# A change to a kernel

A Trainium2 kernel in raw Bass. Each change is traced through the code before it is run; then its result is given, and at the end why.

## The inputs

From the reference program:

~~~python
kernel_name = 'mk_gnn_resnorm_d2_gnn_r32_2594b8'
~~~

The reference program's inputs, by name, type and shape:

~~~text
x: float32 [3125, 16]
src: int32 [103125]
dst: int32 [103125]
edge_attr_13: float32 [103125, 13]
L0_gnn_W1: float32 [16, 16]
L0_gnn_b1: float32 [16]
L0_gnn_W2: float32 [16, 16]
L0_gnn_b2: float32 [16]
L1_gnn_fnet_w1: float32 [13, 32]
L1_gnn_fnet_b1: float32 [32]
L1_gnn_fnet_w2: float32 [32, 256]
L1_gnn_fnet_b2: float32 [256]
L1_gnn_gru_w_ih: float32 [48, 16]
L1_gnn_gru_w_hh: float32 [48, 16]
L1_gnn_gru_b_ih: float32 [48]
L1_gnn_gru_b_hh: float32 [48]
~~~

## The kernel

This version passes the check below. Parts that the changes do not touch are left out, as marked.

~~~python
import concourse.bass as bass
from concourse import mybir
from contextlib import ExitStack
NODES, FEAT, EDGES, EDGE_FEAT, HIDDEN = 3125, 16, 103125, 13, 32
P = 128
NT = 25
ALL = 816
PADS = ALL * P - EDGES
FAR = NODES + -(-PADS // P)
ECH = 12
ECHUNKS = ALL // ECH
SUB = 3
# ... lines 13 to 15 left out
CH = 14
# ... lines 17 to 21 left out
PE_MAX = CH - min(POOL_T)
POOL_MAX = max(POOL_T)
PAIRS = (PE_MAX + 1) // 2
KEYS, LOWS = 2, 13
EC = PE_MAX * P
WIN = 6
# ... lines 28 to 33 left out
GATES = 3 * FEAT
# ... lines 35 to 37 left out
TW = CH // 2 * QW
# ... lines 39 to 41 left out
GROUP = 8
DEG, GCN1, GCN2, GRU1, GRU2 = range(5)
EARLY = 20
EARLY_CHUNKS = CHUNKS - 5
HALVES = ((0, 2 * GROUP), (2 * GROUP, NT))
def gnn_kernel(nc, x_in, xg_in, src_in, src_flat, dst_in, first_in, edge_t, w1_in, b1_in, gw1_in, gb1_in, gw2_in, gb2_in,
               w2_in, b2_in, w2_pair, b2_pair, fold_in, wih_in, whh_in, bih_in, gate_bias_in, ident_in, iota_in, wide_in, twice_h, twice_l, slot_in, keys_in, out):
    f32, i32, bf16, f16 = mybir.dt.float32, mybir.dt.int32, mybir.dt.bfloat16, mybir.dt.float16
    ALU, ACT, AX = mybir.AluOpType, mybir.ActivationFunctionType, mybir.AxisListType
    ds = bass.ds
    ctx = ExitStack()
    with ctx:
        def sb(name, shape, dt=f32):
            return ctx.enter_context(nc.sbuf_tensor(name, shape, dt))
        def sem(name):
            return ctx.enter_context(nc.semaphore(name))
# ... lines 58 to 60 left out
        def carve(floats, parts=P):
            at = taken[0]
# ... lines 63 to 81 left out
        x1 = carve(NT * FEAT).rearrange("p (t f) -> p t f", f=FEAT)
# ... lines 83 to 94 left out
        rings = sb("rings", [P, 5 * ALL + GROUP * FEAT + P])
        hot_h = [rings[:, s * HOT_H:(s + 1) * HOT_H].bitcast(bf16).rearrange("p (j h e) -> p j h e", h=P, e=2) for s in range(2)]
        hot_l = [rings[:, 2 * HOT_H + s * HOT_L:2 * HOT_H + (s + 1) * HOT_L].bitcast(bf16)
                 .rearrange("p (j m e) -> p j m e", m=LS * WIN, e=2) for s in range(2)]
        dst_f, src_f, l_f, rel_f, base_f = (rings[:, k * ALL:(k + 1) * ALL] for k in range(5))
        gw1_blocks = rings[:, 5 * ALL:5 * ALL + GROUP * FEAT]
        slot_matrix = rings[0:CH + 1, 5 * ALL + GROUP * FEAT:5 * ALL + GROUP * FEAT + P]
        key_f, key_p = rings[:, 0:ALL], rings[:, ALL:2 * ALL]
        whh_blocks = rings[:, ALL:ALL + GROUP * GATES]
        wih_blocks = rings[:, ALL + GROUP * GATES:ALL + 2 * GROUP * GATES]
        assert 2 * GROUP * GATES <= ALL
        at = 2 * ALL
        low_f = rings[:, at:at + ALL // 2].bitcast(bf16)
        key_f16 = rings[:, at + ALL // 2:at + ALL].bitcast(f16)
        at += ALL
        x0, z = (rings[:, at + k * NT * FEAT:at + (k + 1) * NT * FEAT].rearrange("p (t f) -> p t f", f=FEAT) for k in range(2))
# ... lines 111 to 120 stand in the diff
        key_ln = sb("key_ln", [P, ALL], bf16)
        rel = sb("rel", [P, ALL], bf16)
        carry_key = sb("carry_key", [P, SUBS], bf16)
        edges_sb = [sb(f"edges_sb{s}", [MLP_ROWS, 2 * P]) for s in range(2)]
        w1_blocks = sb("w1_blocks", [MLP_ROWS, MLP_T * HIDDEN])
# ... lines 126 to 132 stand in the diff
        gw2_blocks = sb("gw2_blocks", [P, GROUP * FEAT])
        gb = [sb("gb1", [P, FEAT]), sb("gb2", [P, FEAT])]
        bih = sb("bih", [P, GATES])
# ... lines 136 to 148 left out
        dinv = sb("dinv", [P, NT, 1])
# ... lines 150 to 156 left out
        psum = [ctx.enter_context(nc.psum_tensor(f"psum{i}", [128, 1024], f32)) for i in range(4)]
        bank = [psum[i // 2][:, (i % 2) * 512:(i % 2) * 512 + 512] for i in range(8)]
        adj_sum = [bank[u][:, 0:LS * W].rearrange("p (l n) -> p l n", n=W) for u in range(PER)]
        mlp_bank, base_bank, xw_bank, count_bank = bank[4:6], bank[4:6], bank[6], bank[7]
        sum_bank, slot_bank, place_bank, pick_bank = bank[0], bank[2], bank[3], bank[4:8] + bank[1:2]
# ... lines 162 to 178 left out
        fast_step = sem("fast_step")
# ... lines 180 to 188 left out
        hidden_stored = [sem(f"hidden_stored{s}") for s in range(2)]
        xw_done = sem("xw_done")
        x0_in = sem("x0_in")
        flat_in = sem("flat_in")
        whh_in_place = sem("whh_in_place")
# ... lines 194 to 196 left out
        parts_ready = sem("parts_ready")
        gcn_parts_ready = sem("gcn_parts_ready")
# ... lines 199 to 204 stand in the diff
        gates_kept = sem("gates_kept")
        gather_turn = sem("gather_turn")
        load_turn = sem("load_turn")
        gathered = [[sem(f"gathered{g}_{s}") for s in range(4)] for g in range(2)]
# ... lines 209 to 242 left out
        table_half = sem("table_half")
        table_ready = sem("table_ready")
        table_stored = sem("table_stored")
# ... lines 246 to 256 left out
        out_ready = sem("out_ready")
        out_stored = sem("out_stored")
        N_CONSTS = 17
        SORTED = "the general path is taken unless the nodes of every sub-chunk lie in order and within its columns"
# ... lines 261 to 267 stand in the diff
                step(c, c % 2, c % 4, c // 4 + 1)
            with nc.Fori(0, CHUNKS // 4 - 2, engines=[eng.engine], hint_back_edge=True) as i:
# ... lines 270 to 273 left out
        def steps_of_two(eng, step):
            for c in range(2):
                step(c, c, 1)
            with nc.Fori(0, ECHUNKS // 2 - 2, engines=[eng.engine], hint_back_edge=True) as i:
                for k in range(2, 4):
                    step(i * 2 + k, k % 2, i + 2)
            for c in range(ECHUNKS - 2, ECHUNKS):
# ... lines 281 to 292 left out
        def _(sp):
# ... lines 294 to 296 left out
            loads = [(ident[:, :], ident_in), (iota[:, :], iota_in), (iota_h[:, :], twice_h), (iota_l[:, :], twice_l),
                     (slot_matrix, slot_in), (turned[:, :], xg_in), (gw1_blocks, gw1_in), (keys[:, :], keys_in),
# ... lines 299 to 303 left out
            for to, what in loads:
                sp.dma_start(to, what).then_inc(consts_in, 16)
# ... lines 306 to 311 left out
            def store_hidden(c, s):
                sp.wait_ge(hidden_ready, c + 1)
                sp.sem_inc(load_turn, 1)
                sp.dma_start(hidden_dram[:, ds(c * EW, EW)], fresh[s]).then_inc(hidden_stored[s], 16)
# ... lines 316 to 325 left out
            store_hidden(ECHUNKS - 1, 1)
            def load_keys(g, c, r):
# ... lines 328 to 331 left out
                sp.dma_start(key_row[r][:, 0:w], keys_flat[:, ds(c * (CH * P) + POOL_T[r] * P, w)].to_broadcast([P, w])
# ... lines 333 to 338 left out
            def turn_nodes(g, t0, t1, done):
                for t in range(t0, t1):
                    at = t % GROUP * FEAT
                    sp.dma_start(turned[at:at + FEAT, t // GROUP * P:(t // GROUP + 1) * P], acc[:, t * P:(t + 1) * P]).then_inc(done, 16)
            for k in range(GCN1, GRU2 + 1):
                g = k - GRU1
                if k == GRU1:
                    with sp.If(general < 1):
                        sp.wait_ge(gcn_done, 2 * len(GCN_BANKS))
                        for c in range(2):
                            load_keys(0, c, c)
# ... lines 350 to 355 stand in the diff
                    sp.dma_start(x0.rearrange("p t f -> p (t f)"), x_in).then_inc(x0_in, 16)
                    with sp.If(general < 1):
# ... lines 358 to 361 left out
                        sp.wait_ge(keys_stored, 16)
                    sp.nop()
# ... lines 364 to 371 stand in the diff
                            if within(c, 2):
                                load_keys(g, c + 2, (r + 2) % 4)
# ... lines 374 to 392 left out
                    sp.nop()
                    sp.wait_ge(node_free, g + 1)
                    turn_nodes(g, EARLY, NT, late_turned)
            sp.wait_ge(table_stored, 64)
            for h, (t0, t1) in enumerate(HALVES):
                sp.wait_ge(out_ready, h + 1)
                sp.dma_start(out[:, t0 * FEAT:t1 * FEAT], z[:, t0:t1, :].rearrange("p t f -> p (t f)")).then_inc(out_stored, 16)
            sp.wait_ge(out_stored, 16 * len(HALVES))
        @block.gpsimd
        def _(pool):
            pool.wait_ge(flag_ready, 1)
            general = pool.value_load(flag_i[0:1, 0:1], min_val=0, max_val=1)
            for ph in range(GCN1, GRU2 + 1):
                g = ph - GRU1
                pool.wait_ge(table_stored, 16 * ph)
# ... lines 408 to 427 left out
                pool.nop()
        @block.scalar
        def _(act):
            act.wait_ge(flag_ready, 1)
            general = act.value_load(flag_i[0:1, 0:1], min_val=0, max_val=1)
            def keep_adjacency(c, s, m):
                _, first = nc.values_load_multi_w_load_instructions(
                    offs[32:33, ds(c * PER, PER)], engines=[act.engine], min_val=0, max_val=AC - W,
                    skip_runtime_bounds_check_because=SORTED)
                for u in range(PER):
                    act.wait_ge(adj_summed, c * PER + (u + 1))
                    if later(c, 1) or u > 0:
# ... lines 440 to 448 stand in the diff
                if g == 0:
                    act.wait_ge(window_ready, c + 1)
                nc.scalar.activation(window[s], window_all[:, ds(c * SLOTS, SLOTS)], ACT.Copy).then_inc(window_copied, 1)
# ... lines 452 to 454 left out
                nc.scalar.activation(window_shows, window[s], ACT.Copy).then_inc(window_shown, 1)
            def copy_sums(g, c, s):
# ... lines 457 to 459 left out
                nc.scalar.activation(sums_sb[s], sum_bank[:, 0:TW + SLOTS], ACT.Copy).then_inc(sums_copied, 1)
            def copy_msg(g, c, s):
# ... lines 462 to 464 left out
                nc.scalar.activation(msg_sb[s][:, 0:HALF], slot_bank[:, 0:HALF], ACT.Copy).then_inc(msg_copied, 1)
            def copy_slots(g, c, s):
# ... lines 467 to 469 left out
                nc.scalar.activation(slots_sb[s], place_bank[:, 0:FEAT], ACT.Copy).then_inc(slots_copied, 1)
            def make_near_hot(g, c, s, r, n):
# ... lines 472 to 475 left out
                nc.scalar.activation(key_far[0][:, 0:w], key_row[r][:, 0:w], ACT.Abs, bias=keys[:, 0:1], scale=-1.0).then_inc(key_near_made, 1)
# ... lines 477 to 480 left out
                nc.scalar.activation(key_far[1][:, 0:w], key_row[r][:, 0:w], ACT.Abs, bias=keys[:, 1:2], scale=-1.0).then_inc(key_far_made, 1)
            def make_far_hot(g, c, s, r):
                w = (CH - POOL_T[r]) * P
                act.wait_ge(key_far_made, c + (1 + g * CHUNKS))
                nc.scalar.activation(key_hot[s][:, EC:EC + w], key_far[1][:, 0:w], ACT.Relu, bias=ones[:, 0:1], scale=-1.0).then_inc(key_hot_ready, 1)
# ... lines 486 to 491 left out
            for ph in range(DEG, GRU2 + 1):
                g = ph - GRU1
                with act.If(general < 1):
                    if ph == DEG:
                        steps_of_two(act, keep_adjacency)
                    elif ph >= GRU1:
# ... lines 498 to 506 left out
                        def step(c, s, r, n):
# ... lines 508 to 515 left out
                            elif g == 0:
# ... lines 517 to 526 left out
                with act.Else():
                    if ph >= GRU1:
                        keep_turned(2 + g)
                        keep_gates(g)
                        with act.Fori(0, TILES) as t:
                            act.wait_ge(g_transposed, t + (2 + g * TILES))
                            nc.scalar.activation(g_hidden_t, bank[7][0:HIDDEN, 256:256 + P], ACT.Copy).then_inc(g_hidden_ready, 1)
                act.nop()
                if ph == GCN1:
                    keep_turned(1)
                if ph >= GRU1:
                    for h, (t0, t1) in enumerate(HALVES):
                        act.wait_ge(rz_in, 2 * g + h + 1)
                        nc.scalar.activation(gate_i[:, t0:t1, 0:32], gate_i[:, t0:t1, 0:32], ACT.Sigmoid).then_inc(rz_out, 1)
# ... lines 541 to 548 stand in the diff
        def _(dve):
            chained = [0, 0, 0]
            def link(ins):
                chained[0] += 1
                ins.then_inc(v_step, 1)
                dve.wait_ge(v_step, chained[0])
            def link_fast(ins):
                chained[1] += 1
                ins.then_inc(fast_step, 1)
                dve.wait_ge(fast_step, chained[1])
            def link_general(ins):
                chained[2] += 1
                ins.then_inc(general_step, 1)
                dve.wait_ge(general_step, chained[2])
# ... lines 563 to 576 left out
            def over_128(to, what, link):
                link(nc.vector.tensor_scalar(to, what, -63.5, 1.0 / P, ALU.add, ALU.mult))
# ... lines 579 to 585 left out
            half = ALL // 2
# ... lines 587 to 624 left out
            nc.vector.tensor_reduce(stat[:, 0, :], worst[:, :], AX.X, ALU.max).then_inc(flags_sum, 1)
# ... lines 626 to 628 left out
            dve.nop().then_inc(flag_ready, 1)
# ... lines 630 to 652 left out
            def relu_hidden(c, s, m):
                dve.wait_ge(mlp_done, c + 1)
                if later(c, 2):
                    dve.wait_ge(hidden_stored[s], m * 16 - 16)
# ... lines 657 to 663 left out
            def add_placed(g, c, s, first):
# ... lines 665 to 668 left out
                nc.vector.tensor_tensor(nodes, nodes, place_bank[0:FEAT, SPAN:2 * SPAN], ALU.add).then_inc(added, 1)
            def make_lows(c):
                of = low_f[:, ds(c * CH, 2 * CH)].rearrange("p (c j o) -> p c j o", j=CH, o=1)[:, :, CH - PE_MAX:CH, :]
                nc.vector.tensor_tensor(low_hot[:, ds(c * PE_MAX, 2 * PE_MAX), 0:LOWS].rearrange("p (c j) b -> p c j b", c=2),
                                        of.to_broadcast([P, 2, PE_MAX, LOWS]),
                                        iota[:, 0:LOWS].rearrange("p (c o b) -> p c o b", c=1, o=1).to_broadcast([P, 2, PE_MAX, LOWS]),
                                        ALU.is_equal).then_inc(low_ready, 2)
            def make_windows(c):
                of = rel[:, ds(c * CH, 2 * CH)].rearrange("p (j o) -> p j o", o=1)
                nc.vector.tensor_tensor(window_all[:, ds(c * SLOTS, 2 * SLOTS)].rearrange("p (j n) -> p j n", n=WIN), of.to_broadcast([P, 2 * CH, WIN]),
                                        iota[:, 0:WIN].rearrange("p (o n) -> p o n", o=1).to_broadcast([P, 2 * CH, WIN]),
                                        ALU.is_equal).then_inc(window_ready, 2)
            def pick_low(g, c, s, r):
# ... lines 682 to 688 left out
                for j in range(0, mine, 2):
# ... lines 690 to 692 left out
                    nc.vector.tensor_tensor(
                        picked[:, j:j + m, :, :], pick_bank[j // 2][:, 0:m * LOWS * FEAT].rearrange("p (j b f) -> p j f b", j=m, f=FEAT),
                        low.rearrange("p j (o b) -> p j o b", o=1).to_broadcast([P, m, FEAT, LOWS]), ALU.mult
                    ).then_inc(picked_low, pair_count(r, j))
                dve.wait_ge(picked_low, pairs_until(g, c) + PAIRS)
                nc.vector.tensor_reduce(xsrc[r][:, POOL_T[r]:CH, :], picked[:, 0:mine, :, :], AX.X, ALU.add).then_inc(xsrc_ready, 1)
            def split(of, to, left, link):
                link(nc.vector.tensor_copy(to(0), of))
                link(nc.vector.tensor_tensor(left, of, to(0), ALU.subtract))
# ... lines 702 to 708 stand in the diff
                    dve.wait_ge(placed, c + (g * CHUNKS - 1))
                nc.vector.tensor_scalar(place[s], iota[:, 0:SPAN], slot_node[:, ds(c, 1)], None,
                                        ALU.is_equal).then_inc(place_ready, 1)
            def widen(g, c, s, r, n):
# ... lines 713 to 717 left out
                nc.vector.tensor_tensor(
                    xwin[s].rearrange("p (j n i) -> p j n i", n=WIN, i=FEAT),
                    xsrc[r].rearrange("p j (o i) -> p j o i", o=1).to_broadcast([P, CH, WIN, FEAT]),
                    window_shows.rearrange("p (j n o) -> p j n o", n=WIN, o=1).to_broadcast([P, CH, WIN, FEAT]),
# ... lines 722 to 728 stand in the diff
                link(nc.vector.tensor_scalar(mean, mean, 1.0 / FEAT, None, ALU.mult))
                link(nc.vector.tensor_tensor(rows_y, rows_y, mean.to_broadcast([P, n, FEAT]), ALU.subtract))
# ... lines 731 to 740 stand in the diff
                return nc.vector.tensor_tensor(gate_i[:, t0:t1, :], bank[4 + k][:, 0:(t1 - t0) * GATES].rearrange("p (t g) -> p t g", g=GATES),
                                               inv_deg[:, t0:t1, :].to_broadcast([P, t1 - t0, GATES]), ALU.mult)
            def open_gates(t0, t1):
                gates = gate_i[:, t0:t1, :]
                nc.vector.tensor_tensor(gates[:, :, 0:32], gates[:, :, 0:32], gate_h[:, t0:t1, 0:32], ALU.add).then_inc(rz_in, 1)
                link(nc.vector.tensor_tensor(gates[:, :, 32:48], gates[:, :, 32:48], over_nodes(bih[:, 32:48], t1 - t0), ALU.add))
            def new_values(t0, t1, turn):
                new = gate_n[:, t0:t1, 0:16]
                dve.wait_ge(rz_out, turn)
                link(nc.vector.tensor_tensor(new, gate_i[:, t0:t1, 0:16], gate_h[:, t0:t1, 32:48], ALU.mult))
                nc.vector.tensor_tensor(new, new, gate_i[:, t0:t1, 32:48], ALU.add).then_inc(n_in, 1)
            def blend(to, t0, t1, turn):
                rows_y, new = y[:, t0:t1, :], gate_n[:, t0:t1, 0:16]
                dve.wait_ge(n_out, turn)
                link(nc.vector.tensor_tensor(rows_y, table[:, t0:t1, :], new, ALU.subtract))
                link(nc.vector.tensor_tensor(rows_y, rows_y, gate_i[:, t0:t1, 16:32], ALU.mult))
                link(nc.vector.tensor_tensor(to[:, t0:t1, :], rows_y, new, ALU.add))
            def general_tiles(ph):
                g = ph - GRU1
                with dve.Fori(0, TILES) as t:
                    dve.wait_ge(g_blocks, t + (1 + ph * TILES))
                    if ph > DEG:
                        nc.vector.tensor_copy(g_idx, gidx[:, ds(t, 1)]).then_inc(g_idx_ready, 1)
                    for b in range(BLOCKS):
                        last = nc.vector.tensor_scalar(wide[:, b * BLK:(b + 1) * BLK], block_iota, float(b * BLK),
                                                       dst_f[:, ds(t, 1)], ALU.add, ALU.is_equal)
                    last.then_inc(g_wide_ready, 1)
                    if ph > DEG:
                        dve.wait_ge(g_gathered[ph], t * 16 + 16)
                    if ph >= GRU1:
                        dve.wait_ge(g_weights, t + (1 + g * TILES))
                        nc.vector.tensor_tensor(g_prod, bank[7][:, 0:FEAT * FEAT].rearrange("p (i o) -> p i o", o=FEAT),
                                                g_x.rearrange("p (i o) -> p i o", o=1).to_broadcast([P, FEAT, FEAT]),
                                                ALU.mult).then_inc(g_prod_ready, 1)
                        dve.wait_ge(g_prod_ready, t + (2 + g * TILES))
                        nc.vector.tensor_reduce(g_msg, g_prod.rearrange("p i o -> p o i"), AX.X, ALU.add).then_inc(g_msg_ready, 1)
                    dve.wait_ge(g_blocks, t + (2 + ph * TILES))
                    dve.wait_ge(g_added, t + (1 + ph * TILES))
                    for b in range(BLOCKS):
                        part = acc[:, b * BLK:(b + 1) * BLK]
                        last = nc.vector.tensor_tensor(part, part, bank[b][0:FEAT, 0:BLK], ALU.add)
                    last.then_inc(g_added, 1)
                dve.wait_ge(g_added, 1 + (ph + 1) * TILES)
# ... lines 784 to 792 stand in the diff
                    if ph == DEG:
                        steps_of_two(dve, edge_step)
                        relu_hidden(ECHUNKS - 1, 1, ECHUNKS // 2)
                        dve.wait_ge(adj_kept, SUBS)
                        nc.vector.memset(adj[:, :, FAR:AC], 0.0).then_inc(tail_zero, 1)
# ... lines 798 to 804 stand in the diff
                            over_128(key_p, key_f, link_fast)
                            link_fast(nc.vector.scalar_tensor_tensor(key_f, key_p, -float(P), key_f, ALU.mult, ALU.add))
                            link_fast(nc.vector.tensor_scalar(key_p, key_p, float(LOWS), float(P), ALU.is_ge, ALU.mult))
                            nc.vector.tensor_tensor(key_f16, key_f, key_p, ALU.add).then_inc(keys_made, 1)
                            dve.wait_ge(sources_in, 16)
                            link_fast(nc.vector.tensor_copy(key_p, key_p.bitcast(i32)))
                            over_128(key_f, key_p, link_fast)
                            link_fast(nc.vector.tensor_scalar(key_p, key_f, float(LOWS), float(LOWS), ALU.is_ge, ALU.mult))
# ... lines 813 to 821 stand in the diff
                                add_placed(g, c - 3, 1 - s, window_first(c - 3))
                            widen(g, c, s, r, n)
# ... lines 824 to 840 left out
                        link_fast(take_gates(g, 0))
                        add_placed(g, CHUNKS - 2, 0, firsts[1])
                        link_fast(take_gates(g, 1))
                        add_placed(g, CHUNKS - 1, 1, firsts[2])
                        dve.wait_ge(added, (g + 1) * CHUNKS)
                        dve.nop().then_inc(node_free, 1)
# ... lines 847 to 852 stand in the diff
                    dve.nop().then_inc(node_free if ph >= GRU1 else g_node_free, 1)
                    if ph >= GRU1:
                        link_general(take_gates(g, 0))
                        link_general(take_gates(g, 1))
                    if ph == DEG:
                        dve.wait_ge(counted, 1)
                        link_general(nc.vector.tensor_copy(count[:, :, :], count_bank[:, 0:NT * FEAT].rearrange("p (t f) -> p t f", f=FEAT)[:, :, 0:1]))
# ... lines 860 to 865 stand in the diff
                    nc.vector.tensor_scalar(var[:, :, :], count[:, :, :], 1.0, None, ALU.add).then_inc(sqrt_in, 1)
                    dve.wait_ge(sqrt_out, 1)
                    link(nc.vector.reciprocal(dinv[:, :, :], var[:, :, :]))
                    link(nc.vector.reciprocal(inv_deg[:, :, :], stat[:, :, :]))
# ... lines 870 to 897 stand in the diff
                    link(take_gates(g, 2))
                    link(take_gates(g, 3))
                    open_gates(*back)
                    if ph == GRU1:
                        dve.wait_ge(table_stored, 16 * ph)
# ... lines 903 to 921 stand in the diff
            pe.wait_ge(dst_ready, 1)
            half = ALL // 2
            for b in range(2):
                last = mm(base_bank[b][:, 0:half], ones[0:1, :], dst_f[0:1, b * half:(b + 1) * half], start=True, stop=True)
            last.then_inc(bases_ready, 1)
            pe.wait_ge(consts_in, 16 * (N_CONSTS + 1))
            mm(xw_bank[:, NT * FEAT:NT * FEAT + CHUNKS], slot_matrix, first_f[:, :], start=True, stop=True)
            def by_groups(to, weights, width):
                for k, (t0, t1) in enumerate(GROUPS):
                    n = (t1 - t0) * FEAT
                    last = mm(to(k, (t1 - t0) * width), turned[0:n, k * P:(k + 1) * P], weights[0:n, 0:(t1 - t0) * width],
                              start=True, stop=True)
                return last
# ... lines 935 to 952 stand in the diff
                for k, (t0, t1) in enumerate(GROUPS):
                    n, w = (t1 - t0) * FEAT, (t1 - t0) * GATES
                    b, c0 = HIDDEN_GATES[k]
                    mm(bank[b][:, c0:c0 + w], ones[0:2, :], gate_bias[:, 0:w], start=True, stop=False)
                    last = mm(bank[b][:, c0:c0 + w], turned[0:n, k * P:(k + 1) * P], whh_blocks[0:n, 0:w], start=False, stop=True)
                last.then_inc(gates_done, 1)
            def node_gates(k):
                t0, t1 = GROUPS[k]
                n, w = (t1 - t0) * FEAT, (t1 - t0) * GATES
                mm(bank[4 + k][:, 0:w], turned[0:n, k * P:(k + 1) * P], wih_blocks[0:n, 0:w], start=True, stop=True).then_inc(node_sums, 1)
            GW = GROUP * FEAT
            by_groups(lambda k, w: xw_bank[:, k * GW:k * GW + w], gw1_blocks, FEAT).then_inc(xw_done, 1)
            pe.wait_ge(flags_sum, 1)
            mm(bank[7][0:1, 256:257], stat[:, 0, :], ones[:, 0:1], start=True, stop=True).then_inc(flags_sum, 1)
# ... lines 967 to 970 left out
            def edge_mlp(c, s, h):
                last = mm(mlp_bank[s][:, h * MLP_T * HIDDEN:(h + 1) * MLP_T * HIDDEN], edges_sb[s][:, h * P:(h + 1) * P],
# ... lines 973 to 981 left out
            def adjacency(c, s, m):
                _, at = nc.values_load_multi_w_load_instructions(
# ... lines 984 to 986 left out
                for u in range(PER):
# ... lines 988 to 995 left out
                    for j in range(SUB):
                        tile = u * SUB + j
                        to = adj_sum[u][:, :, 0:WIN] if j == 0 else adj_sum[u][:, :, ds(at[u * 2 + j - 1], WIN)]
# ... lines 999 to 1003 left out
            def convolve(ph):
                pe.wait_ge(gcn_parts_ready, ph)
                for b, t0, t1 in GCN_BANKS:
                    for t in range(t0, t1):
                        at = (t - t0) * 3 * FEAT
# ... lines 1009 to 1012 left out
            def pick(g, c, s, r):
                pe.wait_ge(key_hot_ready, c + (1 + g * CHUNKS))
                for j in range(CH - POOL_T[r]):
                    if j % 2 == 0 and later(c, 1):
                        pe.wait_ge(picked_low, pairs_until(g, c) + (j // 2 + 1 - PAIRS))
                    at = (j % 2) * LOWS * FEAT
# ... lines 1019 to 1025 left out
            def window_sums(g, c, s, r, n):
# ... lines 1027 to 1040 left out
                for j in range(0, CH, 2):
                    q, at = j // 2 % 4, TW + j * WIN
# ... lines 1043 to 1068 left out
            def place_slots(g, c, s):
# ... lines 1070 to 1073 left out
                mm(place_bank[0:FEAT, SPAN:2 * SPAN], slots_sb[s], place[s], start=True, stop=True).then_inc(placed, 1)
            def general_tiles(ph):
                g = ph - GRU1
                with pe.Fori(0, TILES) as t:
                    if ph >= GRU1:
                        pe.wait_ge(g_prod_ready, t + (1 + g * TILES))
                        pe.wait_ge(g_hidden_in[g], t * 16 + 16)
                        mm(bank[7][0:HIDDEN, 256:256 + P], g_hidden, ident[:, :], start=True, stop=True).then_inc(g_transposed, 1)
                        pe.wait_ge(g_hidden_ready, t + (1 + g * TILES))
                        weights = bank[7][:, 0:FEAT * FEAT]
                        mm(weights, g_hidden_t, w2row, start=True, stop=False).then_inc(g_weights_begun, 1)
                        pe.wait_ge(g_weights_begun, t + (1 + g * TILES))
                        mm(weights, ones[0:1, :], b2row, start=False, stop=True).then_inc(g_weights, 1)
# ... lines 1087 to 1089 left out
                    what = ones[:, 0:FEAT] if ph == DEG else g_x if ph <= GCN2 else g_msg
# ... lines 1091 to 1095 left out
            for ph in range(DEG, GRU2 + 1):
# ... lines 1097 to 1099 left out
                with pe.If(general < 1):
# ... lines 1101 to 1108 left out
                    else:
# ... lines 1110 to 1119 left out
                        pe.wait_ge(parts_ready, g + 1)
# ... lines 1121 to 1134 left out
                with pe.Else():
                    if ph == DEG:
                        steps_of_two(pe, edges_alone)
                        pe.wait_ge(hidden_ready, ECHUNKS)
                    if ph >= GRU1:
# ... lines 1140 to 1142 left out
                    if ph >= GRU1:
# ... lines 1144 to 1146 left out
                    if ph < GRU1:
                        pe.wait_ge(g_node_free, ph + 1)
                        for t in range(NT):
                            last = mm(bank[7][:, t * FEAT:(t + 1) * FEAT], acc[:, t * P:(t + 1) * P], ident[0:FEAT, 0:FEAT],
                                      start=True, stop=True)
# ... lines 1152 to 1161 stand in the diff
                    node_gates(3)
def kernel(**inputs):
# ... lines 1164 to 1168 left out
    def turned(name, shape):
# ... lines 1170 to 1193 left out
    gate_bias = np.concatenate([flat("L1_gnn_gru_b_hh", (1, GATES)), flat("L1_gnn_gru_b_ih", (1, GATES))])
# ... lines 1195 to 1229 left out
~~~

## The check

Each version is built for the chip and then run in the instruction-level simulator with its race detector on. The run must end, and the outputs must be finite and agree with the reference within bounds. A version can fail by a data race, a semaphore race, a deadlock, NaN or inf, wrong values, a read of memory that it has not written, or a refusal by the build. The simulator fills memory that was never written with NaN and refuses most reads of bytes that still belong to an earlier tile.

## Change 1, to the kernel above

~~~diff
--- before.py
+++ after.py
@@ -111,10 +111,9 @@
         at += 2 * NT * FEAT
         table = rings[:, at:at + NT * FEAT].rearrange("p (t f) -> p t f", f=FEAT)
         at += NT * FEAT
-        parts_all = rings[:, at:at + 3 * NT * FEAT // 2].bitcast(bf16)
+        gcn_parts = rings[:, at:at + 3 * NT * FEAT // 2].bitcast(bf16).rearrange("p (t k f) -> p t k f", k=3, f=FEAT)
+        gate_bias = rings[0:2, at:at + GROUP * GATES]
         assert max(at + 3 * NT * FEAT // 2, 2 * (HOT_H + HOT_L)) <= 5 * ALL + GROUP * FEAT + P
-        parts = parts_all.rearrange("p (k t f) -> p k t f", k=3, f=FEAT)
-        gcn_parts = parts_all.rearrange("p (t k f) -> p t k f", k=3, f=FEAT)
         carry = [sb(f"carry{s}", [P, PER, LS], bf16) for s in range(2)]
         gidx = sb("gidx", [P, ALL], i32)
         src_h = sb("src_h", [P, ALL], bf16)
@@ -126,7 +125,7 @@
         fresh_all = sb("fresh", [P, max(2 * EW, ALL)])
         fresh = [fresh_all[:, s * EW:(s + 1) * EW] for s in range(2)]
         dst_i = fresh_all[:, 0:ALL].bitcast(i32)
-        gate_bias = fresh_all[0:2, 0:GROUP * GATES]
+        parts = fresh_all[:, 0:3 * NT * FEAT // 2].bitcast(bf16).rearrange("p (k t f) -> p k t f", k=3, f=FEAT)
         turned = sb("turned", [P, 4 * P])
         y = sb("y", [P, NT, FEAT])
         ident = sb("ident", [P, P])
@@ -199,6 +198,7 @@
         gcn_done = sem("gcn_done")
         to_turn = sem("to_turn")
         turned_done = sem("turned_done")
+        turned_half = sem("turned_half")
         turned_kept = sem("turned_kept")
         weighed = sem("weighed")
         gates_done = sem("gates_done")
@@ -261,7 +261,7 @@
         SLOT_USES = [len(range(r, CHUNKS, 4)) for r in range(4)]
         ROOTS = (DEG, GCN2, GRU2)
         GROUPS = [(g * GROUP, min((g + 1) * GROUP, NT)) for g in range(4)]
-        GCN_BANKS = [(0, 0, 10), (1, 10, 20), (2, 20, NT)]
+        GCN_BANKS = [(0, 0, GROUP), (1, GROUP, 2 * GROUP), (2, 2 * GROUP, NT)]
         HIDDEN_GATES = [(1, 0), (0, 0), (3, 0), (3, GROUP * GATES)]
         def steps(eng, step):
             for c in range(6):
@@ -350,6 +350,7 @@
                         for c in range(2):
                             load_hidden(0, c, c)
                     sp.nop()
+                    sp.dma_start(gate_bias, gate_bias_in).then_inc(whh_in_place, 16)
                 sp.wait_ge(table_ready, k)
                 sp.dma_start(tables[k], table.rearrange("p t f -> p (t f)")).then_inc(table_stored, 16)
                 if k == GCN1:
@@ -364,8 +365,8 @@
                 if k == GCN2:
                     sp.wait_ge(hidden_stored[0], 16 * (ECHUNKS // 2))
                     sp.wait_ge(hidden_stored[1], 16 * (ECHUNKS // 2))
-                    for to, what in ((whh_blocks, whh_in), (wih_blocks, wih_in), (gate_bias, gate_bias_in)):
-                        sp.dma_start(to, what).then_inc(whh_in_place, 16)
+                    sp.dma_start(whh_blocks, whh_in).then_inc(whh_in_place, 16)
+                    sp.dma_start(wih_blocks, wih_in).then_inc(whh_in_place, 16)
                 if k >= GRU1:
                     with sp.If(general < 1):
                         def step(c, s, r, n):
@@ -440,9 +441,11 @@
                         act.wait_ge(adj_kept, c * PER + u)
                     nc.scalar.activation(adj[:, :, ds(first[u], W)], adj_sum[u], ACT.Copy).then_inc(adj_kept, 1)
             def keep_turned(n):
-                act.wait_ge(turned_done, n)
-                nc.scalar.activation(turned[:, 0:3 * P], bank[0][:, 0:3 * P], ACT.Copy)
-                nc.scalar.activation(turned[0:FEAT, 3 * P:4 * P], bank[0][0:FEAT, 3 * P:4 * P], ACT.Copy).then_inc(turned_kept, 1)
+                act.wait_ge(turned_done, 2 * n - 1)
+                nc.scalar.activation(turned[:, 0:2 * P], bank[0][:, 0:2 * P], ACT.Copy).then_inc(turned_half, 1)
+                act.wait_ge(turned_done, 2 * n)
+                nc.scalar.activation(turned[:, 2 * P:3 * P], bank[3][:, 2 * P:3 * P], ACT.Copy)
+                nc.scalar.activation(turned[0:FEAT, 3 * P:4 * P], bank[3][0:FEAT, 3 * P:4 * P], ACT.Copy).then_inc(turned_kept, 1)
             def copy_window(g, c, s):
                 if later(c, 2):
                     act.wait_ge(summed, c + (g * CHUNKS - 1))
@@ -541,8 +544,9 @@
                         act.wait_ge(n_in, 2 * g + h + 1)
                         nc.scalar.activation(gate_n[:, t0:t1, 0:16], gate_n[:, t0:t1, 0:16], ACT.Tanh).then_inc(n_out, 1)
                 if ph in ROOTS:
-                    turn = ROOTS.index(ph)
-                    for h, (t0, t1) in enumerate(HALVES if ph == GRU2 else ((0, NT),)):
+                    turn = {DEG: 0, GCN2: 1, GRU2: 1 + len(GCN_BANKS)}[ph]
+                    pieces = {DEG: ((0, NT),), GCN2: [tiles for b, *tiles in GCN_BANKS], GRU2: HALVES}[ph]
+                    for h, (t0, t1) in enumerate(pieces):
                         act.wait_ge(sqrt_in, turn + h + 1)
                         nc.scalar.activation(var[:, t0:t1, :], var[:, t0:t1, :], ACT.Sqrt).then_inc(sqrt_out, 1)
         @block.vector
@@ -702,7 +706,7 @@
                 link(nc.vector.tensor_copy(to(1), left))
                 link(nc.vector.tensor_tensor(left, left, to(1), ALU.subtract))
                 return nc.vector.tensor_copy(to(2), left)
-            def split_nodes(t0, t1):
+            def split_nodes(t0, t1, link):
                 return split(table[:, t0:t1, :], lambda k: parts[:, k, t0:t1, :], z[:, t0:t1, :], link)
             def make_place(g, c, s):
                 if later(c, 2):
@@ -722,7 +726,7 @@
                     ALU.mult).then_inc(xwin_ready, 1)
             def over_nodes(row, tiles):
                 return row.rearrange("p (o g) -> p o g", o=1).to_broadcast([P, tiles, row.shape[1]])
-            def centre(t0, t1):
+            def centre(t0, t1, link):
                 n = t1 - t0
                 rows_y, mean, spread = y[:, t0:t1, :], stat[:, t0:t1, :], var[:, t0:t1, :]
                 link(nc.vector.tensor_reduce(mean, rows_y, AX.X, ALU.add))
@@ -731,10 +735,28 @@
                 link(nc.vector.tensor_tensor(z[:, t0:t1, :], rows_y, rows_y, ALU.mult))
                 link(nc.vector.tensor_reduce(spread, z[:, t0:t1, :], AX.X, ALU.add))
                 nc.vector.tensor_scalar(spread, spread, 1.0 / FEAT, 1e-5, ALU.mult, ALU.add).then_inc(sqrt_in, 1)
-            def scale(to, t0, t1, turn):
+            def scale(to, t0, t1, turn, link):
                 dve.wait_ge(sqrt_out, turn)
                 link(nc.vector.reciprocal(var[:, t0:t1, :], var[:, t0:t1, :]))
                 return nc.vector.tensor_tensor(to[:, t0:t1, :], y[:, t0:t1, :], var[:, t0:t1, :].to_broadcast([P, t1 - t0, FEAT]), ALU.mult)
+            def convolved(ph, k, link):
+                _, t0, t1 = GCN_BANKS[k]
+                n = t1 - t0
+                rows_y, by_degree = y[:, t0:t1, :], dinv[:, t0:t1, :].to_broadcast([P, n, FEAT])
+                link(nc.vector.tensor_tensor(rows_y, rows_y, table[:, t0:t1, :], ALU.add))
+                link(nc.vector.tensor_tensor(rows_y, rows_y, by_degree, ALU.mult))
+                link(nc.vector.tensor_tensor(rows_y, rows_y, over_nodes(gb[ph - GCN1][:, :], n), ALU.add))
+                if ph == GCN1:
+                    link(nc.vector.tensor_scalar(rows_y, rows_y, 0.0, None, ALU.max))
+                    nc.vector.tensor_tensor(rows_y, rows_y, by_degree, ALU.mult).then_inc(to_turn, 1)
+                else:
+                    dve.wait_ge(x0_in, 16)
+                    link(nc.vector.tensor_tensor(rows_y, rows_y, x0[:, t0:t1, :], ALU.add))
+                    centre(t0, t1, link)
+                    dve.wait_ge(table_stored, 16 * ph)
+                    link(scale(table, t0, t1, 2 + k, link))
+                    if k > 0:
+                        dve.nop().then_inc(table_half if k == 1 else table_ready, 1)
             def take_gates(g, k):
                 t0, t1 = GROUPS[k]
                 dve.wait_ge(node_sums, 4 * g + k + 1)
@@ -784,9 +806,11 @@
             for ph in range(DEG, GRU2 + 1):
                 g = ph - GRU1
                 if ph >= GRU1:
-                    split_nodes(0 if ph == GRU1 else HALVES[1][0], NT).then_inc(parts_ready, 1)
+                    if ph == GRU2:
+                        split_nodes(*HALVES[1], link).then_inc(parts_ready, 1)
                     link(nc.vector.memset(acc, 0.0))
                     if ph == GRU1:
+                        nc.vector.tensor_copy(x1, table)
                         for s in range(2):
                             link(nc.vector.memset(msg_sb[s][:, HALF:P // 2], 0.0))
                 with dve.If(general < 1):
@@ -798,7 +822,15 @@
                         dve.wait_ge(counted, 1)
                         link_fast(nc.vector.tensor_copy(count[:, :, :], count_bank[:, 0:NT].rearrange("p (t o) -> p t o", o=1)))
                     elif ph <= GCN2:
-                        split(table, lambda k: gcn_parts[:, :, k, :], z, link_fast).then_inc(gcn_parts_ready, 1)
+                        if ph == GCN2:
+                            weighed_rows = bank[6][:, 0:NT * FEAT].rearrange("p (t f) -> p t f", f=FEAT)
+                            split(weighed_rows, lambda k: gcn_parts[:, :, k, :], z, link_fast).then_inc(gcn_parts_ready, 1)
+                            link_fast(nc.vector.tensor_copy(table, weighed_rows))
+                            dve.nop().then_inc(table_ready, 1)
+                            dve.wait_ge(hidden_stored[0], 16 * (ECHUNKS // 2))
+                            dve.wait_ge(hidden_stored[1], 16 * (ECHUNKS // 2))
+                        else:
+                            split(table, lambda k: gcn_parts[:, :, k, :], z, link_fast).then_inc(gcn_parts_ready, 1)
                         if ph == GCN1:
                             dve.wait_ge(flat_in, 16)
                             link_fast(nc.vector.tensor_copy(key_f, key_f.bitcast(i32)))
@@ -813,9 +845,13 @@
                             link_fast(nc.vector.tensor_tensor(low_f, key_f, key_p, ALU.subtract))
                         for k, (b, t0, t1) in enumerate(GCN_BANKS):
                             dve.wait_ge(gcn_done, (ph - GCN1) * 3 + k + 1)
-                            last = nc.vector.tensor_reduce(y[:, t0:t1, :], bank[b][:, 0:(t1 - t0) * 3 * FEAT]
-                                                           .rearrange("p (t k f) -> p t f k", k=3, f=FEAT), AX.X, ALU.add)
-                        link_fast(last)
+                            link_fast(nc.vector.tensor_reduce(y[:, t0:t1, :], bank[b][:, 0:(t1 - t0) * 3 * FEAT]
+                                                              .rearrange("p (t k f) -> p t f k", k=3, f=FEAT), AX.X, ALU.add))
+                            convolved(ph, k, link_fast)
+                            if ph == GCN2:
+                                last = split_nodes(t0, t1, link_fast)
+                                if k == 2:
+                                    last.then_inc(parts_ready, 1)
                     else:
                         def step(c, s, r, n):
                             if later(c, 3):
@@ -847,6 +883,9 @@
                 with dve.Else():
                     if ph == DEG:
                         steps_of_two(dve, relu_hidden)
+                    if ph == GCN2:
+                        link_general(nc.vector.tensor_copy(table, bank[6][:, 0:NT * FEAT].rearrange("p (t f) -> p t f", f=FEAT)))
+                        dve.nop().then_inc(table_ready, 1)
                     if ph < GRU1:
                         link_general(nc.vector.memset(acc, 0.0))
                     general_tiles(ph)
@@ -860,6 +899,8 @@
                     elif ph <= GCN2:
                         dve.wait_ge(counted, ph + 1)
                         link_general(nc.vector.tensor_copy(y[:, :, :], bank[7][:, 0:NT * FEAT].rearrange("p (t f) -> p t f", f=FEAT)))
+                        for k in range(len(GCN_BANKS)):
+                            convolved(ph, k, link_general)
                 link(dve.nop())
                 if ph == DEG:
                     nc.vector.tensor_scalar(stat[:, :, :], count[:, :, :], 1.0, None, ALU.max)
@@ -870,28 +911,10 @@
                     link(nc.vector.tensor_tensor(table, y[:, :, :],
                                                  dinv[:, :, :].to_broadcast([P, NT, FEAT]), ALU.mult))
                     dve.nop().then_inc(table_ready, 1)
-                elif ph <= GCN2:
-                    link(nc.vector.tensor_tensor(y[:, :, :], y[:, :, :], table, ALU.add))
-                    link(nc.vector.tensor_tensor(y[:, :, :], y[:, :, :], dinv[:, :, :].to_broadcast([P, NT, FEAT]), ALU.mult))
-                    link(nc.vector.tensor_tensor(y[:, :, :], y[:, :, :], over_nodes(gb[ph - GCN1][:, :], NT), ALU.add))
-                    if ph == GCN1:
-                        link(nc.vector.tensor_scalar(y[:, :, :], y[:, :, :], 0.0, None, ALU.max))
-                        nc.vector.tensor_tensor(y[:, :, :], y[:, :, :], dinv[:, :, :].to_broadcast([P, NT, FEAT]),
-                                                ALU.mult).then_inc(to_turn, 1)
-                        dve.wait_ge(table_stored, 16 * ph)
-                        dve.wait_ge(weighed, 1)
-                        link(nc.vector.tensor_copy(table, bank[1][:, 0:NT * FEAT].rearrange("p (t f) -> p t f", f=FEAT)))
-                        dve.nop().then_inc(table_ready, 1)
-                    else:
-                        dve.wait_ge(x0_in, 16)
-                        link(nc.vector.tensor_tensor(y[:, :, :], y[:, :, :], x0, ALU.add))
-                        dve.wait_ge(table_stored, 16 * ph)
-                        centre(0, NT)
-                        link(scale(x1, 0, NT, 2))
-                        link(nc.vector.tensor_copy(table, x1))
-                        dve.nop().then_inc(table_half, 1)
-                        dve.nop().then_inc(table_ready, 1)
-                else:
+                elif ph == GCN1:
+                    dve.wait_ge(table_stored, 16 * ph)
+                    dve.wait_ge(weighed, 1)
+                elif ph >= GRU1:
                     front, back = HALVES
                     open_gates(*front)
                     new_values(*front, 2 * g + 1)
@@ -903,19 +926,19 @@
                         blend(table, *front, 2 * g + 1)
                         dve.nop().then_inc(table_half, 1)
                         new_values(*back, 2 * g + 2)
-                        link(split_nodes(*front))
+                        link(split_nodes(*front, link))
                         blend(table, *back, 2 * g + 2)
                         dve.nop().then_inc(table_ready, 1)
                     else:
                         blend(y, *front, 2 * g + 1)
                         new_values(*back, 2 * g + 2)
                         link(nc.vector.tensor_tensor(y[:, 0:front[1], :], y[:, 0:front[1], :], x1[:, 0:front[1], :], ALU.add))
-                        centre(*front)
+                        centre(*front, link)
                         blend(y, *back, 2 * g + 2)
                         link(nc.vector.tensor_tensor(y[:, back[0]:NT, :], y[:, back[0]:NT, :], x1[:, back[0]:NT, :], ALU.add))
-                        centre(*back)
-                        scale(z, *front, 3).then_inc(out_ready, 1)
-                        scale(z, *back, 4).then_inc(out_ready, 1)
+                        centre(*back, link)
+                        scale(z, *front, 2 + len(GCN_BANKS), link).then_inc(out_ready, 1)
+                        scale(z, *back, 3 + len(GCN_BANKS), link).then_inc(out_ready, 1)
         @block.tensor
         def _(pe):
             mm = nc.tensor.matmul
@@ -935,18 +958,19 @@
             def turn_group(of, k):
                 t0, t1 = GROUPS[k]
                 n = (t1 - t0) * FEAT
-                return mm(bank[0][0:n, k * P:(k + 1) * P], of[:, t0:t1, :], ident[:, :], start=True, stop=True)
-            def turn_groups(of):
-                for k in range(4):
-                    last = turn_group(of, k)
-                last.then_inc(turned_done, 1)
+                return mm(bank[k // 2 * 3][0:n, k * P:(k + 1) * P], of[:, t0:t1, :], ident[:, :], start=True, stop=True)
+            def turn_half(of, half):
+                turn_group(of, half * 2)
+                turn_group(of, half * 2 + 1).then_inc(turned_done, 1)
             def turn_table(ph):
                 pe.wait_ge(table_half, ph - GCN2)
-                for k in range(2):
-                    turn_group(table, k)
+                turn_half(table, 0)
                 pe.wait_ge(table_ready, ph)
-                turn_group(table, 2)
-                turn_group(table, 3).then_inc(turned_done, 1)
+                turn_half(table, 1)
+            def weigh(k):
+                t0, t1 = GROUPS[k]
+                n, w = (t1 - t0) * FEAT, (t1 - t0) * FEAT
+                return mm(bank[6][:, k * GW:k * GW + w], turned[0:n, k * P:(k + 1) * P], gw2_blocks[0:n, 0:w], start=True, stop=True)
             def hidden_gates(g):
                 pe.wait_ge(turned_kept, 2 + g)
                 pe.wait_ge(whh_in_place, 16 * 3)
@@ -1152,10 +1176,16 @@
                         last.then_inc(counted, 1)
                 pe.nop()
                 if ph == GCN1:
-                    pe.wait_ge(to_turn, 1)
-                    turn_groups(y)
+                    pe.wait_ge(to_turn, 2)
+                    turn_half(y, 0)
+                    pe.wait_ge(turned_half, 1)
+                    weigh(0)
+                    weigh(1)
+                    pe.wait_ge(to_turn, 3)
+                    turn_half(y, 1)
                     pe.wait_ge(turned_kept, 1)
-                    by_groups(lambda k, w: bank[1][:, k * GW:k * GW + w], gw2_blocks, FEAT).then_inc(weighed, 1)
+                    weigh(2)
+                    weigh(3).then_inc(weighed, 1)
                 if ph >= GRU1:
                     pe.wait_ge(late_turned, 16 * (NT - EARLY) * (g + 1))
                     node_gates(2)
~~~

### Trace

1. The diff, in order.
- `parts_all` is dropped. `gcn_parts` keeps its ring bytes; `gate_bias` becomes rows 0:2 of those bytes; `parts` moves into `fresh_all`.
- New semaphore `turned_half`.
- `GCN_BANKS` becomes tiles 0-8, 8-16, 16-25 in banks 0, 1, 2.
- SP: `gate_bias` loads at GRU1; whh and wih stay at GCN2.
- ACT: `keep_turned` works in halves, banks 0 and 3; Sqrt pieces are recounted.
- DVE helpers take a `link`; new `convolved` per bank; `x1` is copied at GRU1; the GCN2 table comes from bank 6 in both branches.
- PE: `turn_half`, `weigh` into bank 6, and a staged GCN1 tail.

2. Ring layout. `x0` starts at 3*816 = 2448, `z` at 2848, `table` at 3248, `gcn_parts` at 3648 to 4248. `gate_bias` takes 3648 to 4032 (8*48 = 384) on two partitions, matching `ones[0:2, :]`. whh and wih lie within 816 to 1632. Does the `gate_bias` DMA overwrite `gcn_parts` still in use? The fast path has `sp.wait_ge(gcn_done, 2 * len(GCN_BANKS))`, that is 6, so both convolutions have read it. The general path never writes `gcn_parts`; SP has passed `table_ready` 2, which follows the early DVE work on those ring bytes. `pe.wait_ge(whh_in_place, 16 * 3)` still counts 2 + 1 DMAs. Nothing printed writes those bytes later, so GRU2 sees the same bias.

3. `parts` in `fresh_all` needs 3*25*16/2 = 600 floats of at least 816. Can a hidden store still be reading it? 68 chunks give 34 stores per slot; before the first split the fast path waits `hidden_stored[0]` and `hidden_stored[1]` for 16*34. SP issues those stores before its GCN phases, so the wait does not circle. In the general path the first write is `split_nodes(*front, link)` in GRU1, after `table_stored` 48. SP stores that table only after its own hidden waits at GCN2. Ordered in both.

4. `parts_ready`. The fast path increments once, on the split for k = 2; tiles 0-8, 8-16 and 16-25 cover all 25. The final copies of k = 0 and 1 carry no increment, but they precede it on the DVE, whose queue is strict FIFO by the Trainium skill's PSUM page, and many linked DVE waits lie between. GRU2 adds the second from `split_nodes(*HALVES[1], link)`, and PE asks for `g + 1`. The front half was split at GRU1's end. In the general path the wait stands in the fast branch only.

5. GCN1 trip. k = 0: `gcn_done` 1, reduce of bank 0, linked; the chain ends in `to_turn` 1. k = 1 gives 2, k = 2 gives 3. PE waits `to_turn` 2, so banks 0 and 1 have been read before `turn_half(y, 0)` writes bank 0, columns 0:256. The DVE may then be reducing bank 2; PE writes banks 0 and 6. ACT reads bank 0 at `turned_done` 1 and raises `turned_half` 1; only then does PE weigh. The second half goes into bank 3, so PE does not collide with ACT on bank 0. That is the rule of the PSUM page of the Trainium skill: two engines must not meet in one bank and quadrant.

6. Is `turned` written under a PE read? ACT's second half writes columns 256:512 while `weigh(0)` and `weigh(1)` read 0:256. `weigh(2)` and `weigh(3)` follow `turned_kept` 1. `turned_done` values: GCN1 1, 2; GRU1 3, 4; GRU2 5, 6; `keep_turned(n)` waits 2n-1 and 2n. For GRU2, the half-0 write follows a later PE matmul than GRU1's `node_gates`, and matmuls complete in program order.

7. Bank 6. `weigh` fills 128+128+128+16 = 400 columns, `NT * FEAT`. Its earlier xw contents made the DEG table, and the DVE passes that before GCN1. The DVE waits `weighed` 1 at GCN1's end. In GCN2 it splits from PSUM: each subtract has one PSUM input and one SBUF input, within the VectorE rule. PE starts `convolve` on `gcn_parts_ready` 2 while the DVE still copies bank 6 into `table`; `convolve` writes banks 0, 1 and 2 by `GCN_BANKS`. Bank 6 returns as a pick bank in GRU1; `parts` and the table come after the linked copy. In the general path the copy is linked before `general_tiles`. The PE's own waits ahead of its block matmuls are in lines left out; its block sums need the one-hot tiles the DVE makes after the copy.

8. Table handshakes. `table_ready`: DEG 1; GCN2's start 2 (either branch); GCN2's k = 2 gives 3; GRU1 4. The GCN1 tail waits `table_stored` 16 before the overwrite. Is there a cycle on `table_stored` 32 inside `convolved`? The nop that raises `table_ready` to 2 stands before it, and SP has only the table store, `x0` and key work ahead, with keys made in GCN1. No cycle. Each `scale(table, ...)` follows that wait. `table_half` 1 comes after k = 1, when tiles 0-16 are written, exactly groups 0 and 1 of `turn_half(table, 0)`.

9. Could `turn_half(table, 0)` meet the DVE? It writes bank 0 while the DVE reads bank 2; bank 0 was reduced before `table_half`. `turn_half(table, 1)` writes bank 3 after `table_ready`; in GRU2 `place_bank` has been drained by GRU1's `added` wait. `hidden_gates` overwrites banks 0 and 3 only after `turned_kept`.

10. Square roots. DEG uses 1. GCN2's pieces wait 2, 3, 4, and `scale` waits `2 + k`. GRU2: turn 4, so 5 and 6, against `2 + 3` and `3 + 3`. ACT has no other printed work in GCN2 ahead of them. `*tiles` unpacks to two values.

11. Chains. `convolved` uses `link_fast` in the If and `link_general` in the Else, outside any Fori, so the build-time counts match the taken branch. `z`, `stat`, `var` and `y` are sliced per k; the unlinked last copy of a split reads `z` of its own tiles only. `convolve` needs 9*48 = 432 of 512 columns.

12. `nc.vector.tensor_copy(x1, table)` at GRU1 is unlinked. The table it reads was linked in `scale`; two linked memsets follow, and `blend` rewrites `table` far later. `x1` is read in GRU2. The bytes behind `carve` are left out; the old version also wrote `x1` at about this point and held it until GRU2.

13. No fault was found. The riskiest new access is `parts` over the store buffer, closed by the two `hidden_stored` waits, next to the bank 6 reads beside `convolve`, closed by its banks 0-2. What remains open is the left-out PE code of the GRU phases. The forecast is that the version passes.

Verdict before the run: it passes the check (chance of passing: 85 in 100).

### Result

The version passed the check. It also gave the right result on a Trainium2 chip.

## Why change 1 passed

A near version failed with a data race:

~~~text
PsumBankConflict: PSUM bank conflict (core 0): PE WRITE(psum0) and the earlier DVE READ(psum0) both use PSUM bank 1, partitions 0-31, and nothing orders them: the earlier instruction is DVE instruction #511 and engine PE is only synchronized with DVE instructions through #510.
Prior Instruction I-4430 : DVE TensorCopy out=[dt.float32@rings_set+3248:[[4336, 128], [1, 400]]] in=[dt.float32@psum0_set+512:[[1024, 128], [1, 400]]]  update:S[fast_step]++1
[cut]
~~~

From that version to this one:

~~~diff
--- before.py
+++ after.py
@@ -824,5 +824,5 @@
                     elif ph <= GCN2:
                         if ph == GCN2:
-                            weighed_rows = bank[1][:, 0:NT * FEAT].rearrange("p (t f) -> p t f", f=FEAT)
+                            weighed_rows = bank[6][:, 0:NT * FEAT].rearrange("p (t f) -> p t f", f=FEAT)
                             split(weighed_rows, lambda k: gcn_parts[:, :, k, :], z, link_fast).then_inc(gcn_parts_ready, 1)
                             link_fast(nc.vector.tensor_copy(table, weighed_rows))
@@ -885,5 +885,5 @@
                         steps_of_two(dve, relu_hidden)
                     if ph == GCN2:
-                        link_general(nc.vector.tensor_copy(table, bank[1][:, 0:NT * FEAT].rearrange("p (t f) -> p t f", f=FEAT)))
+                        link_general(nc.vector.tensor_copy(table, bank[6][:, 0:NT * FEAT].rearrange("p (t f) -> p t f", f=FEAT)))
                         dve.nop().then_inc(table_ready, 1)
                     if ph < GRU1:
@@ -971,5 +971,5 @@
                 t0, t1 = GROUPS[k]
                 n, w = (t1 - t0) * FEAT, (t1 - t0) * FEAT
-                return mm(bank[1][:, k * GW:k * GW + w], turned[0:n, k * P:(k + 1) * P], gw2_blocks[0:n, 0:w], start=True, stop=True)
+                return mm(bank[6][:, k * GW:k * GW + w], turned[0:n, k * P:(k + 1) * P], gw2_blocks[0:n, 0:w], start=True, stop=True)
             def hidden_gates(g):
                 pe.wait_ge(turned_kept, 2 + g)
~~~

The place most likely to break is the start of GCN2 on the fast path. The DVE reads the weighed rows from PSUM in two places: first in `split(weighed_rows, ...)`, whose first copy and first subtract read them and whose last copy raises `gcn_parts_ready`, and then in `link_fast(nc.vector.tensor_copy(table, weighed_rows))`. PE begins `convolve` after `pe.wait_ge(gcn_parts_ready, ph)`, so nothing holds it back for that last read. Its matmuls go by `GCN_BANKS`, to banks 0, 1 and 2.

In the near version the rows lay in `bank[1]`. The message names the copy: a TensorCopy into `rings_set+3248`, which is `table`, from `psum0_set+512`, which is bank 1, updating `fast_step`. PE was synchronized only through DVE instruction #510, the one just before. The PE instruction is not named; it is likely a `convolve` matmul for tiles 8 to 16.

`bank[6][:, 0:NT * FEAT]` keeps the rows out of those banks, and `weigh` writes the same 400 columns there. The rule, from the PSUM page of the Trainium skill, is that two engines must not meet in one bank and quadrant; the message applies it.

The parent kernel also read `bank[1]` into `table`, but in GCN1, with `link` and then `table_ready`, ahead of the GCN2 split that releases PE.

The trace in hindsight. The forecast was right. Step 7 decided it: it saw that `convolve` starts while the DVE still copies bank 6, and closed that with banks 0, 1 and 2; the near run confirms that nothing orders the two. Step 3 holds: 68 chunks give 34 stores per slot. Step 7 is false in one detail: only the first subtract of the split has a PSUM input, and the second reads `left` and `to(1)`, both in SBUF; the VectorE rule is kept all the same. Steps 6, 7 and 12 leaned on left-out lines (the gate order in the GRU phases, the general path's block waits, `carve`); the passing run settles only those on the path it took, and the `fast_step` in the near version's message suggests that this was the fast path, so the general path's block waits stay open.

To carry over. When a change makes an engine read a PSUM bank again after the increment that releases PE, check that the matmuls so released write other banks, or that the increment follows the last read.
